# On-chip construction of the bf16 identity and attention masks from a compact fp32 mask load

A Trainium2 kernel in raw Bass, reviewed for correctness before it was run.

## The reference

~~~python
import numpy as np
import jax
import jax.numpy as jnp
def _softmax(x, axis=-1):
    return jax.nn.softmax(x, axis=axis)
def _gelu(x):
    return jax.nn.gelu(x, approximate=True)
def _silu(x):
    return jax.nn.silu(x)
def _sigmoid(x):
    return jax.nn.sigmoid(x)
def _layernorm(x, axis=-1, eps=1e-05):
    m = jnp.mean(x, axis=axis, keepdims=True)
    v = jnp.var(x, axis=axis, keepdims=True)
    return (x - m) / jnp.sqrt(v + eps)
def _scatter_add(tgt, idx, src, axis=0):
    return tgt.at[idx].add(src)
def _segment_sum(src, seg, n):
    return jax.ops.segment_sum(src, seg, n)
kernel_name = 'mk_macaron_d1_jaxref_r8_ecc560'
def setup_inputs(seed: int=0):
    np.random.seed(seed)
    _w = jnp.asarray
    def _L0_attn_setup():
        import jax, jax.numpy as jnp
        import numpy as np
        B, L, DM = (4, 256, 128)
        EXPAND, N, W = (2, 16, 4)
        DIN = EXPAND * DM
        def _ssm_fft_conv(x, log_dt, A_re, A_im, C_re, C_im, D_skip):
            Ll = x.shape[-1]
            dt = jnp.exp(log_dt)[:, None]
            A = A_re + 1j * A_im
            C = C_re + 1j * C_im
            dtA = dt * A
            dB = (jnp.exp(dtA) - 1.0) / A
            ell = jnp.arange(Ll, dtype=jnp.float32)
            vand = jnp.exp(dtA[:, :, None] * ell)
            K = 2.0 * jnp.real(jnp.einsum('hn,hnl->hl', C * dB, vand))
            n_fft = 2 * Ll
            y = jnp.fft.irfft(jnp.fft.rfft(x, n=n_fft) * jnp.fft.rfft(K, n=n_fft)[None], n=n_fft)[..., :Ll]
            return y + D_skip[None, :, None] * x
        key = jax.random.key(seed)
        ks = jax.random.split(key, 9)
        hidden_states = jax.random.normal(ks[0], (B, L, DM), dtype=jnp.float32)
        in_proj_w = jax.random.normal(ks[1], (2 * DIN, DM), dtype=jnp.float32) * 0.02
        conv_w = jax.random.normal(ks[2], (DIN, W), dtype=jnp.float32) * 0.2
        conv_b = jnp.zeros((DIN,), dtype=jnp.float32)
        out_proj_w = jax.random.normal(ks[3], (DM, DIN), dtype=jnp.float32) * 0.02
        log_dt = jax.random.uniform(ks[4], (DIN,), dtype=jnp.float32, minval=jnp.log(0.001), maxval=jnp.log(0.1))
        A_re = -0.5 * jnp.ones((DIN, N), dtype=jnp.float32)
        A_im = jnp.broadcast_to(jnp.pi * jnp.arange(N, dtype=jnp.float32), (DIN, N)).copy()
        C_re = jax.random.normal(ks[5], (DIN, N), dtype=jnp.float32) * 0.5
        C_im = jax.random.normal(ks[6], (DIN, N), dtype=jnp.float32) * 0.5
        D_skip = jax.random.normal(ks[7], (DIN,), dtype=jnp.float32)
        return {'hidden_states': hidden_states, 'in_proj_w': in_proj_w, 'conv_w': conv_w, 'conv_b': conv_b, 'out_proj_w': out_proj_w, 'log_dt': log_dt, 'A_re': A_re, 'A_im': A_im, 'C_re': C_re, 'C_im': C_im, 'D_skip': D_skip}
    _L0_attn_in = _L0_attn_setup()
    def _L0_ffn_setup():
        import jax, jax.numpy as jnp
        import numpy as np
        DIM = 128
        DEPTH = 2
        HEADS = 8
        DIM_HEAD = 64
        WINDOW = 64
        INNER = HEADS * DIM_HEAD
        HID = int(DIM * 4 * 2 / 3)
        B, N = (2, 1024)
        QK_SCALE = 8.0
        def shift_token(t):
            t1, t2 = jnp.split(t, 2, axis=-1)
            t2 = jnp.pad(t2, ((0, 0), (1, 0), (0, 0)))[:, :-1]
            return jnp.concatenate([t1, t2], axis=-1)
        def l2norm(t):
            return t / jnp.clip(jnp.linalg.norm(t, axis=-1, keepdims=True), 1e-12)
        def rotate_half(x):
            x1, x2 = jnp.split(x, 2, axis=-1)
            return jnp.concatenate([-x2, x1], axis=-1)
        def rotary_xpos(q, k):
            n = q.shape[-2]
            half_idx = jnp.arange(0, DIM_HEAD, 2, dtype=jnp.float32)
            inv_freq = 1.0 / 10000.0 ** (half_idx / DIM_HEAD)
            t = jnp.arange(n, dtype=jnp.float32)
            freqs = t[:, None] * inv_freq[None, :]
            freqs = jnp.concatenate([freqs, freqs], axis=-1)
            base = (half_idx + 0.4 * DIM_HEAD) / (1.4 * DIM_HEAD)
            power = (t - n // 2) / float(WINDOW // 2)
            scale = base[None, :] ** power[:, None]
            scale = jnp.concatenate([scale, scale], axis=-1)
            cos, sin = (jnp.cos(freqs), jnp.sin(freqs))
            q = q * cos * scale + rotate_half(q) * sin * scale
            k = k * cos / scale + rotate_half(k) * sin / scale
            return (q, k)
        def local_attention(q, k, v):
            b, h, n, d = q.shape
            w = n // WINDOW
            bq = q.reshape(b, h, w, WINDOW, d) * QK_SCALE
            bk = k.reshape(b, h, w, WINDOW, d)
            bv = v.reshape(b, h, w, WINDOW, d)
            def look_around(t):
                p = jnp.pad(t, ((0, 0), (0, 0), (1, 0), (0, 0), (0, 0)))
                return jnp.concatenate([p[:, :, :w], p[:, :, 1:]], axis=3)
            bk, bv = (look_around(bk), look_around(bv))
            bt = jnp.arange(n).reshape(w, WINDOW)
            btp = jnp.pad(bt, ((1, 0), (0, 0)), constant_values=-1)
            btk = jnp.concatenate([btp[:w], btp[1:]], axis=1)
            sim = jnp.einsum('bhwid,bhwjd->bhwij', bq, bk)
            i = bt[:, :, None]
            j = btk[:, None, :]
            mask = (i < j) | (i > j + WINDOW) | (j == -1)
            sim = jnp.where(mask, -jnp.finfo(sim.dtype).max, sim)
            attn = jax.nn.softmax(sim, axis=-1)
            out = jnp.einsum('bhwij,bhwjd->bhwid', attn, bv)
            return out.reshape(b, h, n, d)
        def _layer(x, wqkv, qs, ksc, wo, lg, lb, w1, b1, w2, b2):
            b, n, _ = x.shape
            h = shift_token(x)
            qkv = h @ wqkv
            q, k, v = jnp.split(qkv, 3, axis=-1)
            to_heads = lambda t: t.reshape(b, n, HEADS, DIM_HEAD).transpose(0, 2, 1, 3)
            q, k, v = (to_heads(q), to_heads(k), to_heads(v))
            q = l2norm(q) * qs
            k = l2norm(k) * ksc
            q, k = rotary_xpos(q, k)
            o = local_attention(q, k, v)
            o = o.transpose(0, 2, 1, 3).reshape(b, n, INNER)
            x = x + o @ wo
            h = shift_token(x)
            mu = h.mean(-1, keepdims=True)
            var = h.var(-1, keepdims=True)
            h = (h - mu) / jnp.sqrt(var + 1e-05) * lg + lb
            h = h @ w1 + b1
            a, g = jnp.split(h, 2, axis=-1)
            h = a * jax.nn.gelu(g, approximate=False)
            x = x + h @ w2 + b2
            return x
        key = jax.random.key(seed)
        ks = jax.random.split(key, 6)
        return {'x': jax.random.normal(ks[0], (B, N, DIM), jnp.float32), 'wqkv': jax.random.normal(ks[1], (DEPTH, DIM, 3 * INNER), jnp.float32) * 0.02, 'q_scale': jnp.ones((DEPTH, DIM_HEAD), jnp.float32), 'k_scale': jnp.ones((DEPTH, DIM_HEAD), jnp.float32), 'wo': jax.random.normal(ks[2], (DEPTH, INNER, DIM), jnp.float32) * 0.02, 'ln_g': jnp.ones((DEPTH, DIM), jnp.float32), 'ln_b': jnp.zeros((DEPTH, DIM), jnp.float32), 'w1': jax.random.normal(ks[3], (DEPTH, DIM, 2 * HID), jnp.float32) * 0.02, 'b1': jnp.zeros((DEPTH, 2 * HID), jnp.float32), 'w2': jax.random.normal(ks[4], (DEPTH, HID, DIM), jnp.float32) * 0.02, 'b2': jnp.zeros((DEPTH, DIM), jnp.float32)}
    _L0_ffn_in = _L0_ffn_setup()
    _d = {'L0_attn_hidden_states': _L0_attn_in['hidden_states'], 'L0_attn_in_proj_w': _L0_attn_in['in_proj_w'], 'L0_attn_conv_w': _L0_attn_in['conv_w'], 'L0_attn_conv_b': _L0_attn_in['conv_b'], 'L0_attn_out_proj_w': _L0_attn_in['out_proj_w'], 'L0_attn_log_dt': _L0_attn_in['log_dt'], 'L0_attn_A_re': _L0_attn_in['A_re'], 'L0_attn_A_im': _L0_attn_in['A_im'], 'L0_attn_C_re': _L0_attn_in['C_re'], 'L0_attn_C_im': _L0_attn_in['C_im'], 'L0_attn_D_skip': _L0_attn_in['D_skip'], 'L0_ffn_wqkv': _L0_ffn_in['wqkv'], 'L0_ffn_q_scale': _L0_ffn_in['q_scale'], 'L0_ffn_k_scale': _L0_ffn_in['k_scale'], 'L0_ffn_wo': _L0_ffn_in['wo'], 'L0_ffn_ln_g': _L0_ffn_in['ln_g'], 'L0_ffn_ln_b': _L0_ffn_in['ln_b'], 'L0_ffn_w1': _L0_ffn_in['w1'], 'L0_ffn_b1': _L0_ffn_in['b1'], 'L0_ffn_w2': _L0_ffn_in['w2'], 'L0_ffn_b2': _L0_ffn_in['b2']}
    _x0 = _d['L0_attn_hidden_states']
    _d['L0_attn_hidden_states'] = jax.random.normal(jax.random.fold_in(jax.random.key(seed), 1), (2, 1024, 128), dtype=_x0.dtype)
    del _x0
    return _d
def reference(L0_attn_hidden_states, L0_attn_in_proj_w, L0_attn_conv_w, L0_attn_conv_b, L0_attn_out_proj_w, L0_attn_log_dt, L0_attn_A_re, L0_attn_A_im, L0_attn_C_re, L0_attn_C_im, L0_attn_D_skip, L0_ffn_wqkv, L0_ffn_q_scale, L0_ffn_k_scale, L0_ffn_wo, L0_ffn_ln_g, L0_ffn_ln_b, L0_ffn_w1, L0_ffn_b1, L0_ffn_w2, L0_ffn_b2):
    def _L0_attn_ref(hidden_states, in_proj_w, conv_w, conv_b, out_proj_w, log_dt, A_re, A_im, C_re, C_im, D_skip):
        import jax, jax.numpy as jnp
        import numpy as np
        B, L, DM = (4, 256, 128)
        EXPAND, N, W = (2, 16, 4)
        DIN = EXPAND * DM
        def _ssm_fft_conv(x, log_dt, A_re, A_im, C_re, C_im, D_skip):
            Ll = x.shape[-1]
            dt = jnp.exp(log_dt)[:, None]
            A = A_re + 1j * A_im
            C = C_re + 1j * C_im
            dtA = dt * A
            dB = (jnp.exp(dtA) - 1.0) / A
            ell = jnp.arange(Ll, dtype=jnp.float32)
            vand = jnp.exp(dtA[:, :, None] * ell)
            K = 2.0 * jnp.real(jnp.einsum('hn,hnl->hl', C * dB, vand))
            n_fft = 2 * Ll
            y = jnp.fft.irfft(jnp.fft.rfft(x, n=n_fft) * jnp.fft.rfft(K, n=n_fft)[None], n=n_fft)[..., :Ll]
            return y + D_skip[None, :, None] * x
        b, l, d = hidden_states.shape
        xz = jnp.einsum('bld,ed->bel', hidden_states, in_proj_w)
        x, z = jnp.split(xz, 2, axis=1)
        xp = jnp.pad(x, ((0, 0), (0, 0), (W - 1, 0)))
        x = jax.lax.conv_general_dilated(xp, conv_w[:, None, :], window_strides=(1,), padding='VALID', dimension_numbers=('NCH', 'OIH', 'NCH'), feature_group_count=x.shape[1])
        x = jax.nn.silu(x + conv_b[None, :, None])
        x = _ssm_fft_conv(x, log_dt, A_re, A_im, C_re, C_im, D_skip)
        x = x * jax.nn.silu(z)
        out = jnp.einsum('bel,de->bld', x, out_proj_w)
        return out
    def _L0_ffn_ref(x, wqkv, q_scale, k_scale, wo, ln_g, ln_b, w1, b1, w2, b2):
        import jax, jax.numpy as jnp
        import numpy as np
        DIM = 128
        DEPTH = 2
        HEADS = 8
        DIM_HEAD = 64
        WINDOW = 64
        INNER = HEADS * DIM_HEAD
        HID = int(DIM * 4 * 2 / 3)
        B, N = (2, 1024)
        QK_SCALE = 8.0
        def shift_token(t):
            t1, t2 = jnp.split(t, 2, axis=-1)
            t2 = jnp.pad(t2, ((0, 0), (1, 0), (0, 0)))[:, :-1]
            return jnp.concatenate([t1, t2], axis=-1)
        def l2norm(t):
            return t / jnp.clip(jnp.linalg.norm(t, axis=-1, keepdims=True), 1e-12)
        def rotate_half(x):
            x1, x2 = jnp.split(x, 2, axis=-1)
            return jnp.concatenate([-x2, x1], axis=-1)
        def rotary_xpos(q, k):
            n = q.shape[-2]
            half_idx = jnp.arange(0, DIM_HEAD, 2, dtype=jnp.float32)
            inv_freq = 1.0 / 10000.0 ** (half_idx / DIM_HEAD)
            t = jnp.arange(n, dtype=jnp.float32)
            freqs = t[:, None] * inv_freq[None, :]
            freqs = jnp.concatenate([freqs, freqs], axis=-1)
            base = (half_idx + 0.4 * DIM_HEAD) / (1.4 * DIM_HEAD)
            power = (t - n // 2) / float(WINDOW // 2)
            scale = base[None, :] ** power[:, None]
            scale = jnp.concatenate([scale, scale], axis=-1)
            cos, sin = (jnp.cos(freqs), jnp.sin(freqs))
            q = q * cos * scale + rotate_half(q) * sin * scale
            k = k * cos / scale + rotate_half(k) * sin / scale
            return (q, k)
        def local_attention(q, k, v):
            b, h, n, d = q.shape
            w = n // WINDOW
            bq = q.reshape(b, h, w, WINDOW, d) * QK_SCALE
            bk = k.reshape(b, h, w, WINDOW, d)
            bv = v.reshape(b, h, w, WINDOW, d)
            def look_around(t):
                p = jnp.pad(t, ((0, 0), (0, 0), (1, 0), (0, 0), (0, 0)))
                return jnp.concatenate([p[:, :, :w], p[:, :, 1:]], axis=3)
            bk, bv = (look_around(bk), look_around(bv))
            bt = jnp.arange(n).reshape(w, WINDOW)
            btp = jnp.pad(bt, ((1, 0), (0, 0)), constant_values=-1)
            btk = jnp.concatenate([btp[:w], btp[1:]], axis=1)
            sim = jnp.einsum('bhwid,bhwjd->bhwij', bq, bk)
            i = bt[:, :, None]
            j = btk[:, None, :]
            mask = (i < j) | (i > j + WINDOW) | (j == -1)
            sim = jnp.where(mask, -jnp.finfo(sim.dtype).max, sim)
            attn = jax.nn.softmax(sim, axis=-1)
            out = jnp.einsum('bhwij,bhwjd->bhwid', attn, bv)
            return out.reshape(b, h, n, d)
        def _layer(x, wqkv, qs, ksc, wo, lg, lb, w1, b1, w2, b2):
            b, n, _ = x.shape
            h = shift_token(x)
            qkv = h @ wqkv
            q, k, v = jnp.split(qkv, 3, axis=-1)
            to_heads = lambda t: t.reshape(b, n, HEADS, DIM_HEAD).transpose(0, 2, 1, 3)
            q, k, v = (to_heads(q), to_heads(k), to_heads(v))
            q = l2norm(q) * qs
            k = l2norm(k) * ksc
            q, k = rotary_xpos(q, k)
            o = local_attention(q, k, v)
            o = o.transpose(0, 2, 1, 3).reshape(b, n, INNER)
            x = x + o @ wo
            h = shift_token(x)
            mu = h.mean(-1, keepdims=True)
            var = h.var(-1, keepdims=True)
            h = (h - mu) / jnp.sqrt(var + 1e-05) * lg + lb
            h = h @ w1 + b1
            a, g = jnp.split(h, 2, axis=-1)
            h = a * jax.nn.gelu(g, approximate=False)
            x = x + h @ w2 + b2
            return x
        for l in range(DEPTH):
            x = _layer(x, wqkv[l], q_scale[l], k_scale[l], wo[l], ln_g[l], ln_b[l], w1[l], b1[l], w2[l], b2[l])
        return x
    x = L0_attn_hidden_states
    x = x + 0.5 * _L0_ffn_ref(_layernorm(x, axis=-1), L0_ffn_wqkv, L0_ffn_q_scale, L0_ffn_k_scale, L0_ffn_wo, L0_ffn_ln_g, L0_ffn_ln_b, L0_ffn_w1, L0_ffn_b1, L0_ffn_w2, L0_ffn_b2)
    x = x + _L0_attn_ref(_layernorm(x, axis=-1), L0_attn_in_proj_w, L0_attn_conv_w, L0_attn_conv_b, L0_attn_out_proj_w, L0_attn_log_dt, L0_attn_A_re, L0_attn_A_im, L0_attn_C_re, L0_attn_C_im, L0_attn_D_skip)
    x = x + 0.5 * _L0_ffn_ref(_layernorm(x, axis=-1), L0_ffn_wqkv, L0_ffn_q_scale, L0_ffn_k_scale, L0_ffn_wo, L0_ffn_ln_g, L0_ffn_ln_b, L0_ffn_w1, L0_ffn_b1, L0_ffn_w2, L0_ffn_b2)
    return x
_drawn_inputs = setup_inputs
def setup_inputs(seed=0):
    import zlib
    import numpy as np
    out = dict(_drawn_inputs(seed))
    spreads = {'L0_attn_conv_b': (0.0, 0.8),
     'L0_attn_A_re': (-0.5, 0.6),
     'L0_ffn_q_scale': (1.0, 0.6),
     'L0_ffn_k_scale': (1.0, 0.6),
     'L0_ffn_ln_g': (1.0, 0.6),
     'L0_ffn_ln_b': (0.0, 0.8),
     'L0_ffn_b1': (0.0, 0.8),
     'L0_ffn_b2': (0.0, 0.1)}
    factors = {'L0_attn_in_proj_w': 8.0,
     'L0_attn_conv_w': 8.0,
     'L0_attn_out_proj_w': 8.0,
     'L0_attn_log_dt': 64.0,
     'L0_attn_A_im': 64.0,
     'L0_attn_C_re': 64.0,
     'L0_attn_C_im': 64.0,
     'L0_attn_D_skip': 8.0,
     'L0_ffn_wqkv': 3.356,
     'L0_ffn_wo': 3.345,
     'L0_ffn_w1': 5.294,
     'L0_ffn_w2': 5.208}
    for name, (base, spread) in spreads.items():
        noise = np.random.default_rng([zlib.crc32(name.encode()), seed]).standard_normal(out[name].shape)
        drawn = base * np.exp(spread * noise) if base else spread * noise
        out[name] = jnp.asarray(drawn.astype(out[name].dtype))
    for name, factor in factors.items():
        out[name] = (out[name] * factor).astype(out[name].dtype)
    return out
~~~

## The kernel before

This version passed the check below.

Parts that the change does not touch are left out, as marked.

~~~python
from contextlib import ExitStack
import numpy as np
import concourse.bass as bass
from concourse import mybir
F32 = mybir.dt.float32
BF16 = mybir.dt.bfloat16
ALU = mybir.AluOpType
ACT = mybir.ActivationFunctionType
AX = mybir.AxisListType
P = 128
B, N = 2, 1024
T = B * N
TILES = T // P
SEQ_TILES = N // P
CHUNK = 512
CHUNKS = T // CHUNK
D = 128
H, DH = 8, 64
INNER = H * DH
WIN = 64
DEPTH = 2
HID = D * 4 * 2 // 3
HB = [(f, min(P, HID - f)) for f in range(0, HID, P)]
EPS = 1e-5
MASKED = -1e38
C_ID, C_CEN, C_ONE, C_FLAG, C_W = 0, P, 2 * P, 3 * P, 3 * P + TILES
NPAR = 10
INITS = 8
DIN, NS = 2 * D, 16
GC = P // NS
GR = DIN // GC
TV = list(range(16)) + [16 * a for a in range(8)] + [16 * a + 1 for a in range(8)] + [P]
NTV = len(TV)
SEL = 2 * P - GC
TRING = 2
ARENA = 37920
MIX_LOADS = 8
PI_A = 6.28125
PI_B = float(np.float32(np.round((2 * np.pi - PI_A) * 2 ** 20) / 2 ** 20))
PI_C = float(np.float32(2 * np.pi - PI_A - PI_B))
PI_IN = 3.1415925
MAGIC = 1.5 * 2 ** 23
T_BANKS = 2
def bc(ap, shape):
    return ap.to_broadcast(list(shape))
def build(nc, ins, kpad, out):
    with ExitStack() as ctx:
        def sb(name, shape, dt=F32):
            return ctx.enter_context(nc.sbuf_tensor(name, shape, dt))
        def sem(name):
            return ctx.enter_context(nc.semaphore(name))
        consts = sb("consts", [P, C_W])
        ident = consts[:, C_ID:C_ID + P]
        center = consts[:, C_CEN:C_CEN + P]
        ones = consts[:, C_ONE:C_ONE + P]
        flag = consts[:, C_FLAG:C_FLAG + TILES]
        ident_bf = sb("ident_bf", [P, P], BF16)
        masks = sb("masks", [P, TILES, P], BF16)
        par = sb("par", [P, NPAR])
        x_main = sb("x_main", [P, T])
# ... lines 61 to 66 left out
        exp_half = sb("exp_half", [P, TILES])
        kT = sb("kT", [P, 4, 4, WIN])
        v = [sb(f"v{i}", [P, H, DH + 1]) for i in range(2)]
        vmix = [sb(f"vmix{i}", [P, H, DH + 1]) for i in range(2)]
        ssum = sb("ssum", [P, 2 * H])
        smax = sb("smax", [P, 2 * H])
        rn = sb("rn", [P, 2 * H])
        mx = sb("mx", [P, H])
        rsum = sb("rsum", [P, H])
        vare = sb("vare", [P, TILES])
        rstd = sb("rstd", [P, TILES])
        arena = sb("arena", [P, ARENA])
        def carver(at):
            def take(*shape):
                nonlocal at
                n = int(np.prod(shape))
                ap = arena[:, at:at + n]
                at += n
                assert at <= ARENA, at
                names = "abcde"[:len(shape)]
                if len(shape) > 1:
                    ap = ap.rearrange(f"p ({' '.join(names)}) -> p {' '.join(names)}",
                                      **{k: v_ for k, v_ in zip(names, shape)})
                return ap
            return take
        common = 2 * CHUNK + CHUNK
        take = carver(0)
        sqf = take(2, CHUNK)
        diag = take(4, P)
        rot_a = take(DEPTH, TILES, 2, DH)
        rot_b = take(DEPTH, TILES, 2, DH)
        raw_c = take(SEQ_TILES, 2, DH)
        raw_s = take(SEQ_TILES, 2, DH)
        qks = take(DEPTH, 2, DH)
        hs = [take(P) for _ in range(2)]
        sq = take(2 * INNER)
        t1 = take(2 * INNER)
        t2 = take(2 * INNER)
        qkn = take(2 * INNER)
        qT = take(4, P)
        subt = take(2, 4, P)
        prob = take(2, 4, P)
        pT = take(2, 4, P)
        on = take(H, DH)
        oT = take(4, P)
        hsh = take(2, CHUNK)
        y = take(T)
        gel = take(2, CHUNK)
        hid = take(2, CHUNK)
        take = carver(common)
        v_t = take(2, GR, P)
        g_t = take(2, GR, P)
        xs = take(2, TILES, P)
        ysb = xs.rearrange("p a b c -> p (a b c)").rearrange("p (h t) -> p h t", t=TILES)
        x_tok = take(DIN, TILES)
        zs1 = take(T)
        zs = [xb[:, 1:1 + T], zs1]
        toep = take(TRING, GC, P)
        w_t = take(2, GR, NTV)
        ust = take(2, GR, TILES)
        sh = take(2, GR, TILES)
        rbd = take(2, 2, 4, GC, TILES)
        tmp = sqf
        yz = rbd.rearrange("p a b c d e -> p (a b c d e)").rearrange("p (a b) -> p a b", a=4)
        ipw = take(2 * DIN)
        opw = take(2, D)
        sel = take(SEL)
        tv = take(NTV)
        blockd = take(GC)
        early = rbd.rearrange("p a b c d e -> p (a b c d e)")
        cw, ipk = (early[:, i * 4 * DIN:(i + 1) * 4 * DIN].rearrange("p (k h) -> p k h", k=4) for i in range(2))
        prm = take(5, GR)
        chp = take(4)
        early = sh.rearrange("p a b c -> p (a b c)")
        sm = early[:, 0:12 * GR].rearrange("p (i g) -> p i g", g=GR)
        ca = early[:, 16 * GR:32 * GR].rearrange("p (c g a) -> p c g a", c=2, g=GR)
        kp = ust.rearrange("p a b c -> p (a b c)")[:, 0:4 * P].rearrange("p (a t) -> p a t", a=2)
        pre = [x_tok.rearrange("p a b -> p (a b)"), xs.rearrange("p a b c -> p (a b c)")]
        bank = [ctx.enter_context(nc.psum_tensor(f"bank{i}", [P, CHUNK], F32)) for i in range(8)]
        QK = [bank[0], bank[1]]
        SC = [bank[2], bank[3]]
        TB = [bank[4], bank[5]]
        OB = [bank[6], bank[7]]
        WO = bank[7][:, 384:512]
        s_const = sem("s_const")
        s_raw = sem("s_raw")
        s_x = sem("s_x")
        s_wa = sem("s_wa")
        s_wf = sem("s_wf")
        s_rot = sem("s_rot")
        s_init = sem("s_init")
        s_hs = sem("s_hs")
        s_qk = sem("s_qk")
        s_sq = sem("s_sq")
        s_t12 = sem("s_t12")
        s_ss = sem("s_ss")
        s_ssm = sem("s_ssm")
        s_rn = sem("s_rn")
        s_add = sem("s_add")
        s_qkn = sem("s_qkn")
        s_T = sem("s_T")
        s_Tf = sem("s_Tf")
        s_sc = sem("s_sc")
        s_mx = sem("s_mx")
        s_sub = sem("s_sub")
        s_exp = sem("s_exp")
        s_pv = sem("s_pv")
        s_vm = sem("s_vm")
        s_rs = sem("s_rs")
        s_on = sem("s_on")
        s_wo = sem("s_wo")
        s_res = sem("s_res")
        s_hsh = sem("s_hsh")
        s_cen = sem("s_cen")
        s_csb = sem("s_csb")
        s_sqf = sem("s_sqf")
# ... lines 183 to 227 left out
        K_SLOT = {(0, 0): 0, (1, 0): 1, (1, 1): 2, (0, 1): 3}
        def xa_count(layers, m):
            return (layers + 2 * m + 1) * CHUNKS
        def t_before(s):
            return 3 + 6 * (s - 2)
        def t_base(lx):
            return lx * (6 * TILES)
        def steps(eng, step):
            step(0, 0)
# ... lines 237 to 244 left out
        def live(s, lag):
            return not isinstance(s, int) or 0 <= s - lag < TILES
        def t_uses(s):
            if isinstance(s, int) and s < 2:
# ... lines 249 to 253 left out
            else:
                names = ["qT", "kT", "pT0", "pT1", "v", "oT"]
                first, par_ = t_before(s), 1
            return {n: (first + j, (par_ + j) % 2) for j, n in enumerate(names)}
        def col(t, width=P):
            return bass.ds(t * P, width)
        def attention_pe(pe, lx):
            pe.wait_ge(s_wa, (lx + 1) * 32)
            base, tb = lx * TILES, t_base(lx)
            def take(uses, name):
                n, b = uses[name]
                if not isinstance(n, int) or n >= T_BANKS:
                    pe.wait_ge(s_Tf, tb + n - 1)
                return TB[b]
            def step(s, p):
                uses = t_uses(s)
                if live(s, 1):
                    pe.wait_ge(s_qkn, base + s)
                    for name, o in (("qT", 0), ("kT", INNER)):
                        bk = take(uses, name)
                        for j in range(4):
                            last = pe.transpose(bk[:, j * P:(j + 1) * P], qkn[:, o + j * P:o + (j + 1) * P], ident)
                        last.then_inc(s_T, 1)
                if live(s, 0):
# ... lines 278 to 284 left out
                if live(s, 2):
                    pe.wait_ge(s_exp, base + s - 1)
                    for r in range(2):
                        bk = take(uses, f"pT{r}")
                        for j in range(4):
                            last = pe.transpose(bk[:, j * P:(j + 1) * P], prob[:, r, j, :], ident)
                        last.then_inc(s_T, 1)
                if live(s, 1):
# ... lines 293 to 296 left out
                    for r in range(2):
                        pe.matmul(SC[r][:, :], ident_bf[:, :],
                                  bc(masks[:, bass.ds(s - 1, 1), :], (P, 4, P)),
                                  start=True, stop=False, skip_group_check=True)
                    for hb in range(4):
                        for w in range(2):
                            ka = K_SLOT[(q, 0)]
                            kb = K_SLOT[(q, 1)] if w else K_SLOT[(1 - q, 1)]
                            for r in range(2):
                                last = pe.matmul(
                                    SC[r][WIN * w:WIN * (w + 1), hb * P:(hb + 1) * P],
                                    qT[DH * r:DH * (r + 1), hb, WIN * w:WIN * (w + 1)],
                                    kT[DH * r:DH * (r + 1), hb, ka:kb + 1:kb - ka, :],
                                    start=False, stop=True, skip_group_check=True)
                    last.then_inc(s_sc, 1)
                if live(s, 2):
# ... lines 313 to 317 left out
                    for h in range(H):
                        for w, vv in ((0, vmix[p]), (1, v[p])):
                            last = pe.matmul(OB[h // 4][WIN * w:WIN * (w + 1), (h % 4) * 65:(h % 4 + 1) * 65],
                                             pT[:, h % 2, h // 2, WIN * w:WIN * (w + 1)], vv[:, h, :],
                                             start=True, stop=True, skip_group_check=True)
                    last.then_inc(s_pv, 1)
# ... lines 324 to 327 left out
                if live(s, 2):
                    pe.wait_ge(s_on, base + s - 1)
                    bk = take(uses, "oT")
                    for j in range(4):
                        last = pe.transpose(bk[:, j * P:(j + 1) * P],
                                            on[:, 2 * j:2 * j + 2, :].rearrange("p a b -> p (a b)"), ident)
                    last.then_inc(s_T, 1)
                    pe.wait_ge(s_Tf, tb + uses["oT"][0] + 1)
# ... lines 336 to 385 left out
        def attention_dve(dve, lx, l):
# ... lines 387 to 394 left out
            def step(s, p):
                if live(s, 0):
# ... lines 397 to 403 left out
                    for j in range(2):
# ... lines 405 to 408 left out
                        dve.tensor_tensor(o2[:, :, 0:32], src[:, :, 32:64], bc(tbb[:, :, j, 0:32], (P, H, 32)), ALU.mult)
                        dve.tensor_tensor(o2[:, :, 32:64], src[:, :, 0:32], bc(tbb[:, :, j, 32:64], (P, H, 32)),
                                          ALU.mult).then_inc(s_t12, 1)
                    dve.wait_ge(s_sq, base + s + 1)
# ... lines 413 to 423 left out
                if live(s, 1):
# ... lines 425 to 427 left out
                    for r in range(2):
                        last = dve.tensor_tensor(subt[:, r, :, :], SC[r][:, :].rearrange("p (h d) -> p h d", d=P),
                                                 bc(mx[:, 4 * r:4 * r + 4].unsqueeze(2), (P, 4, P)), ALU.subtract)
                    last.then_inc(s_sub, 1)
                if live(s, 2):
# ... lines 433 to 438 left out
                    for g in range(2):
                        ob = OB[g][:, 0:260].rearrange("p (h d) -> p h d", h=4)
                        last = dve.tensor_tensor(on[:, 4 * g:4 * g + 4, :], ob[:, :, 0:64],
                                                 bc(rsum[:, 4 * g:4 * g + 4].unsqueeze(2), (P, 4, DH)), ALU.mult)
                    last.then_inc(s_on, 1)
                    dve.wait_ge(s_wo, base + s - 1)
# ... lines 445 to 453 left out
        def attention_pool(pool, lx):
            base, tb = lx * TILES, t_base(lx)
            def step(s, p):
# ... lines 457 to 461 left out
                if live(s, 0):
# ... lines 463 to 467 left out
                    pool.tensor_tensor(qkn[:, :].rearrange("p (h d) -> p h d", d=DH),
                                       t1[:, :].rearrange("p (h d) -> p h d", d=DH),
                                       bc(rn[:, :].unsqueeze(2), (P, 2 * H, DH)), ALU.mult).then_inc(s_qkn, 1)
            steps(pool, step)
        def shift_dve(dve, n, src, ready):
# ... lines 473 to 520 left out
        def norm_dve(dve, n, dst, off, gb):
# ... lines 522 to 524 left out
            for c in range(CHUNKS):
                k = n * CHUNKS + c
                if c:
                    dve.wait_ge(s_rb, k)
                dve.tensor_tensor(diag[:, :, :], bc(ident.unsqueeze(1), (P, 4, P)),
                                  bc(rstd[:, 4 * c:4 * c + 4].unsqueeze(2), (P, 4, P)), ALU.mult).then_inc(s_diag, 1)
                dve.wait_ge(s_rb, k + 1)
                dve.wait_ge(s_csb, k + 1)
# ... lines 533 to 541 left out
        FB = len(HB)
        def up(c):
            return 2 * (c % 2)
        def ffn_pe(pe, lx, n, m):
            pe.wait_ge(s_wf, (lx + 1) * (16 * (FB + 2)))
# ... lines 547 to 579 left out
                act.wait_ge(s_ag, kb + u + 1)
                if u > 1:
                    act.wait_ge(s_hid, kb + u - 1)
                act.activation(gel[0:w, u % 2, :], bank[2 * (u % 2) + 1][0:w, :], ACT.Gelu,
                               bias=par[0:w, 7 + f:8 + f]).then_inc(s_gel, 1)
        def ffn_dve(dve, lx):
            kb = lx * (CHUNKS * FB)
            def finish(c):
                dve.wait_ge(s_down, kb + (c + 1) * FB)
                sl = slice(1 + c * CHUNK, 1 + (c + 1) * CHUNK)
                dve.scalar_tensor_tensor(out=xa[:, sl], in0=bank[6 + c % 2][:, :], scalar=par[:, 2:3],
                                         in1=xb[:, sl], op0=ALU.add, op1=ALU.add).then_inc(s_xa, 1)
            for u in range(CHUNKS * FB):
                c, f = divmod(u, FB)
                _, w = HB[f]
                dve.wait_ge(s_gel, kb + u + 1)
                if u > 1:
                    dve.wait_ge(s_down, kb + u - 1)
                dve.scalar_tensor_tensor(out=hid[0:w, u % 2, :], in0=bank[2 * (u % 2)][0:w, :],
                                         scalar=par[0:w, 4 + f:5 + f], in1=gel[0:w, u % 2, :],
                                         op0=ALU.add, op1=ALU.mult).then_inc(s_hid, 1)
                if f == 0 and c:
                    finish(c - 1)
            finish(CHUNKS - 1)
        def layer_norm_index(m, l):
            return 4 * m + 1 + l
        def outer(m):
            return 4 * m
        def main_ready(m):
            return lambda c: (s_x, 16) if m == 0 else (s_mix, CHUNKS)
        def rotary_dve(dve, m):
            dve.wait_ge(s_raw, 48 * (m + 1))
            for l in range(DEPTH):
                for half in range(B):
                    t = slice(half * SEQ_TILES, (half + 1) * SEQ_TILES)
                    for tab, raw, to, fro in ((rot_a, raw_c, slice(0, DH), slice(0, DH)),
                                              (rot_b, raw_s, slice(0, 32), slice(32, 64)),
                                              (rot_b, raw_s, slice(32, 64), slice(0, 32))):
                        last = dve.tensor_tensor(tab[:, l, t, :, to], raw[:, :, :, to],
                                                 bc(qks[:, l, :, fro].unsqueeze(1), (P, SEQ_TILES, 2, to.stop - to.start)),
                                                 ALU.mult)
            last.then_inc(s_rot, 1)
            dve.wait_ge(s_rot, m + 1)
        def macaron_pe(pe, m):
            norm_pe(pe, outer(m), x_main, False, main_ready(m))
            with pe.Fori(0, DEPTH) as l:
                lx = l + DEPTH * m
                attention_pe(pe, lx)
                norm_pe(pe, layer_norm_index(m, l), xb, True, None, n_plain=1 + 2 * m - 0)
                ffn_pe(pe, lx, layer_norm_index(m, l), m)
        def macaron_act(act, m):
            norm_act(act, outer(m), xa, 1)
            with act.Fori(0, DEPTH) as l:
                lx = l + DEPTH * m
                attention_act(act, lx)
                norm_act(act, layer_norm_index(m, l), y, 0)
                ffn_act(act, lx)
        def macaron_dve(dve, m):
            rotary_dve(dve, m)
            norm_dve(dve, outer(m), xa, 1, None)
            with dve.Fori(0, DEPTH) as l:
# ... lines 641 to 658 left out
        NMIX = outer(0) + 3
        def mixer_pe(pe):
# ... lines 661 to 663 left out
            for g in range(GR):
                q, half = g % (P // GC), g // (P // GC)
                last = pe.matmul(bank[7][:, half * P:(half + 1) * P], sel[:, P - GC - GC * q:2 * P - GC - GC * q],
                                 g_t[:, 0, g, :], start=(q == 0), stop=(q == P // GC - 1), skip_group_check=True)
            last.then_inc(s_kk, 1)
            for c in range(2):
                pe.wait_ge(s_row, c + 1)
                row = pre[1].rearrange("p (g t) -> p g t", g=GR)
                for k in range(GR // 4):
# ... lines 673 to 675 left out
                    for j in range(4):
                        last = pe.transpose(bank[n % 2][:, j * P:(j + 1) * P], row[:, 4 * k + j, :], ident)
                    last.then_inc(s_vt, 1)
            pe.wait_ge(s_ve, 2 * (GR // 4))
            norm_pe(pe, NMIX, x_main, False, lambda c: (s_mac, 1))
            pe.wait_ge(s_ipk, 1)
            u = 0
# ... lines 683 to 702 left out
            for blk in range(2):
                for c in range(CHUNKS):
# ... lines 705 to 708 left out
                    for j in range(4):
                        last = pe.transpose(bank[2 + n % 2][:, j * P:(j + 1) * P], xs[:, blk, 4 * c + j, :], ident)
                    last.then_inc(s_xt, 1)
            pe.wait_ge(s_xe, 2 * CHUNKS)
# ... lines 713 to 723 left out
            for q in range(GR // 4):
# ... lines 725 to 727 left out
                for j in range(4):
                    g = 4 * q + j
                    pe.wait_ge(s_toep[g % TRING], 16 * (g // TRING + 1))
                    for c in range(2):
                        pe.matmul(bank[6 + q % 2][:, j * P:(j + 1) * P], g_t[:, c, g, :],
                                  rbd[:, q % 2, c, j, :, :].rearrange("p h t -> p (h t)"),
                                  start=(c == 0), stop=False, skip_group_check=True)
                    for hh in range(GC):
                        last = pe.matmul(bank[6 + q % 2][:, j * P + hh * TILES:j * P + (hh + 1) * TILES],
                                         toep[:, g % TRING, hh, :], x_tok[:, g * GC + hh, :],
                                         start=False, stop=True, skip_group_check=True)
                    last.then_inc(s_yg, 1)
            pe.wait_ge(s_ye, GR // 4)
# ... lines 741 to 748 left out
            for c in range(CHUNKS):
                for blk in range(2):
# ... lines 751 to 753 left out
                    for j in range(4):
                        last = pe.transpose(bank[n % 2][:, j * P:(j + 1) * P],
                                            ysb[:, blk * P:(blk + 1) * P, 4 * c + j], ident)
                    last.then_inc(s_yt, 1)
                if c:
# ... lines 759 to 795 left out
        def mixer_dve(dve):
            linked = [0]
            def link(ins):
                linked[0] += 1
                ins.then_inc(s_link, 1)
                dve.wait_ge(s_link, linked[0])
            dve.wait_ge(s_mc, 16 * MIX_LOADS)
# ... lines 803 to 805 left out
            a_re, a_im, c_re, c_im = (prm[:, i, :] for i in range(1, 5))
            dve.tensor_tensor(ipk, cw, bc(ipw[:, 0:DIN].unsqueeze(1), (P, 4, DIN)), ALU.mult).then_inc(s_ipk, 1)
            dve.wait_ge(s_dt, 1)
            dve.tensor_tensor(ar, dt, a_re, ALU.mult)
# ... lines 810 to 812 left out
            kk = pre[1][:, n_t:2 * n_t]
            tvb = bc(tv.unsqueeze(1), (P, GR, NTV))
            dve.tensor_tensor(gt(pre[0][:, 0:n_t]), bc(ar.unsqueeze(2), (P, GR, NTV)), tvb, ALU.mult).then_inc(s_tr, 1)
            link(dve.tensor_tensor(gt(ph), bc(ai.unsqueeze(2), (P, GR, NTV)), tvb, ALU.mult))
            for c, quarter in ((1, 0.0), (0, 0.25)):
                r = wf[:, c, :]
# ... lines 819 to 830 left out
            link(dve.tensor_tensor(w_t.rearrange("p c g t -> p c (g t)"), w_t.rearrange("p c g t -> p c (g t)"),
                                   bc(pre[0][:, 0:n_t].unsqueeze(1), (P, 2, n_t)), ALU.mult))
            w1r, w1i = w_t[:, 0, :, 1], w_t[:, 1, :, 1]
            s_ = lambda i: sm[:, i, :]
# ... lines 835 to 856 left out
            war, wai = w_t[:, 0, :, 16:24], w_t[:, 1, :, 16:24]
            b8 = lambda i: bc(s_(i).unsqueeze(2), (P, GR, 8))
            x8 = [pre[0][:, i * GR * 8:(i + 1) * GR * 8].rearrange("p (g a) -> p g a", g=GR) for i in range(2)]
            tt(ca[:, 0, :, :], b8(6), war, ALU.mult)
# ... lines 861 to 864 left out
            link(tt(ca[:, 1, :, :], ca[:, 1, :, :], x8[1], ALU.add))
            def outer_product(out, ar_, ai_, imag, negate=False):
                o4 = out.rearrange("p g (a b) -> p g a b", b=16)
                t4 = pre[0].rearrange("p (g a b) -> p g a b", g=GR, b=16)
                lo = lambda ap, k: bc(ap[:, k, :].unsqueeze(2), (P, 8, 16))
                wb = w_t[:, :, :, 0:16]
                shape = (P, GR, 8, 16)
                left = lambda ap: bc(ap.unsqueeze(3), shape)
                right = lambda c: bc(wb[:, c, :, :].unsqueeze(2), shape)
                tt(o4, left(ar_), right(1 if imag else 0), ALU.mult)
                link(tt(t4, left(ai_), right(0 if imag else 1), ALU.mult))
                of, tf = out.rearrange("p g t -> p (g t)"), pre[0]
                if negate:
                    return dve.scalar_tensor_tensor(out=of, in0=of, scalar=-1.0, in1=tf, op0=ALU.mult, op1=ALU.subtract)
                return tt(of, of, tf, ALU.add if imag else ALU.subtract)
            outer_product(g_t[:, 0, :, :], ca[:, 0, :, :], ca[:, 1, :, :], False).then_inc(s_g, 1)
            dve.wait_ge(s_g, 1)
            link(outer_product(g_t[:, 1, :, :], ca[:, 0, :, :], ca[:, 1, :, :], True, True))
# ... lines 883 to 894 left out
            for n in range(2 * (GR // 4)):
# ... lines 896 to 900 left out
                tt(t4, bank[4 + n % 2][:, :].rearrange("p (g h t) -> p g h t", g=4, h=GC),
                   bc(blockd.unsqueeze(1).unsqueeze(3), (P, 4, GC, TILES)), ALU.mult).then_inc(s_um, 1)
                dve.wait_ge(s_um, n + 1)
                dve.tensor_reduce(ust[:, c, 4 * q:4 * q + 4, :], t4.rearrange("p g h t -> p g t h"), AX.X,
                                  ALU.add).then_inc(s_ur, 1)
            dve.wait_ge(s_ur, 2 * (GR // 4))
            u5 = ust.rearrange("p c g (b j) -> p c g b j", b=B)
            wr = bc(w_t[:, 0, :, NTV - 1].unsqueeze(1).unsqueeze(3), (P, 2, GR, B))
            wi = bc(w_t[:, 1, :, NTV - 1].unsqueeze(2), (P, GR, B))
            pa = tmp[:, 0, 0:2 * GR * B].rearrange("p (c g b) -> p c g b", c=2, g=GR)
            pb = tmp[:, 1, 0:2 * GR * B].rearrange("p (c g b) -> p c g b", c=2, g=GR)
            for j in range(1, SEQ_TILES):
                tt(pa, u5[:, :, :, :, j - 1], wr, ALU.mult)
                tt(pb[:, 0], u5[:, 1, :, :, j - 1], wi, ALU.mult)
# ... lines 915 to 919 left out
            dve.memset(s6[:, :, :, 0:1], 0.0)
            link(dve.tensor_copy(s6[:, :, :, 1:SEQ_TILES],
                                 ust.rearrange("p c g (b j) -> p (c g) b j", b=B)[:, :, :, 0:SEQ_TILES - 1]))
            for q in range(GR // 4):
                if q > 1:
                    dve.wait_ge(s_yg, 4 * (q - 1))
                for c in range(2):
                    tt(rbd[:, q % 2, c], bc(sh[:, c, 4 * q:4 * q + 4, :].unsqueeze(2), (P, 4, GC, TILES)),
                       bc(blockd.unsqueeze(1).unsqueeze(3), (P, 4, GC, TILES)), ALU.mult).then_inc(s_r, 1)
            def residual(c):
                dve.wait_ge(s_op, c + 1)
                xm = x_main[:, c * CHUNK:(c + 1) * CHUNK]
                tt(xm, xm, bank[2 + c % 2][:, :], ALU.add).then_inc(s_mix, 1)
            for n in range(2 * CHUNKS):
                c, blk = divmod(n, 2)
                dve.wait_ge(s_yt, n + 1)
                if blk == 0 and c > 1:
                    dve.wait_ge(s_op, c - 1)
                tt(yz[:, 2 * (c % 2) + blk, :], bank[n % 2][:, :], zs[blk][:, c * CHUNK:(c + 1) * CHUNK],
                   ALU.mult).then_inc(s_yz, 1)
                if blk and c:
                    residual(c - 1)
            residual(CHUNKS - 1)
        def mixer_pool(pool):
            norm_pool(pool, NMIX)
        def mixer_sync(sp):
            sp.wait_ge(s_mac, 1)
            for dst, name in ((prm, "prm"), (tv, "tv"), (blockd, "blockd"), (sel, "sel"), (ipw, "ipw"), (opw, "opw"),
                              (cw, "cw"), (chp, "chp")):
                sp.dma_start(dst, ins[name]).then_inc(s_mc, 16)
            sp.wait_ge(s_kp, 1)
            sp.dma_start(kpad.rearrange("(a p) t -> p a t", p=P), kp).then_inc(s_kd, 16)
            sp.wait_ge(s_kd, 16)
            for g in range(GR):
                if g >= TRING:
                    sp.wait_ge(s_yg, g - TRING + 1)
                src = bass.AP(tensor=kpad.tensor, offset=kpad.offset + g * GC * 2 * P, ap=[[1, P], [2 * P, GC], [1, P]])
                sp.dma_start(toep[:, g % TRING, :, :], src).then_inc(s_toep[g % TRING], 16)
        block = ctx.enter_context(nc.Block())
        @block.sync
        def _(sp):
            sp.dma_start(consts[:, :], ins["consts"]).then_inc(s_const, 16)
            sp.dma_start(x_main[:, :], ins["x"]).then_inc(s_x, 16)
            sp.dma_start(ident_bf[:, :], ins["ident_bf"]).then_inc(s_const, 16)
            sp.dma_start(masks[:, :, :], ins["masks"]).then_inc(s_const, 16)
            def rotary_loads():
                sp.dma_start(raw_c, ins["rot_c"]).then_inc(s_raw, 16)
                sp.dma_start(raw_s, ins["rot_s"]).then_inc(s_raw, 16)
                sp.dma_start(qks, ins["qks"]).then_inc(s_raw, 16)
            rotary_loads()
            for lx in range(2 * DEPTH):
                l = lx % DEPTH
                if lx:
                    sp.wait_ge(s_wo, lx * TILES)
                sp.dma_start(wqkv[:, :], ins["wqkv"][l]).then_inc(s_wa, 16)
                sp.dma_start(wo[:, :, :], ins["wo"][l].rearrange("(j p) n -> p j n", p=P)).then_inc(s_wa, 16)
                if lx:
                    sp.wait_ge(s_xa, xa_count(lx, (lx - 1) // DEPTH))
                sp.dma_start(w1[:, :], ins["w1"][l]).then_inc(s_wf, 16)
                for f, (at, w) in enumerate(HB):
                    sp.dma_start(w2[0:w, f, :], ins["w2"][l][at:at + w, :]).then_inc(s_wf, 16)
                sp.dma_start(par[:, :], ins["par"][l]).then_inc(s_wf, 16)
                if lx == DEPTH:
                    mixer_sync(sp)
                    sp.wait_ge(s_mix, CHUNKS)
                    rotary_loads()
            sp.wait_ge(s_mac, 2)
            sp.dma_start(out, x_main[:, :]).then_inc(s_out, 16)
            sp.wait_ge(s_out, 16)
        @block.gpsimd
        def _(pool):
            pool.memset(exp_half[:, :], -0.5).then_inc(s_init, 1)
            pool.memset(xa[:, 0:1], 0.0).then_inc(s_init, 1)
            pool.memset(xb[:, 0:1], 0.0).then_inc(s_init, 1)
            pool.memset(kT[:, :, :, :], 0.0).then_inc(s_init, 1)
            for i in range(2):
                pool.memset(v[i][:, :, :], 1.0).then_inc(s_init, 1)
                pool.memset(vmix[i][:, :, :], 0.0).then_inc(s_init, 1)
            pool.wait_ge(s_init, INITS)
            pool.wait_ge(s_const, 16 * 3)
            macaron_pool(pool, 0)
            mixer_pool(pool)
            macaron_pool(pool, 1)
        @block.scalar
        def _(act):
            act.wait_ge(s_init, INITS)
            macaron_act(act, 0)
            mixer_act(act)
            macaron_act(act, 1)
        @block.vector
        def _(dve):
            dve.wait_ge(s_const, 16 * 3)
            dve.wait_ge(s_init, INITS)
            macaron_dve(dve, 0)
            mixer_dve(dve)
            macaron_dve(dve, 1)
        @block.tensor
        def _(pe):
            pe.wait_ge(s_const, 16 * 3)
            macaron_pe(pe, 0)
            mixer_pe(pe)
            macaron_pe(pe, 1)
def shape_constants():
    consts = np.zeros((P, C_W), np.float32)
    consts[:, C_ID:C_ID + P] = np.eye(P)
    consts[:, C_CEN:C_CEN + P] = np.eye(P) - 1.0 / P
    consts[:, C_ONE:C_ONE + P] = 1.0
    flag = np.ones(TILES)
    flag[::SEQ_TILES] = 0
    consts[:, C_FLAG:] = flag
    import ml_dtypes
    bf16 = ml_dtypes.bfloat16
    i = np.arange(WIN)[:, None]
    j = np.arange(WIN)[None, :]
    own, older = i >= j, j >= i
    keep = np.zeros((TILES, P, P), bool)
    keep[:, 0:WIN, 0:WIN], keep[:, 0:WIN, WIN:] = own, older
    keep[:, WIN:, 0:WIN], keep[:, WIN:, WIN:] = older, own
    keep[::SEQ_TILES, 0:WIN, WIN:] = False
    masks = np.where(keep, 0.0, MASKED).transpose(1, 0, 2).astype(bf16)
    half = np.arange(0, DH, 2, dtype=np.float32)
    inv = np.float32(1.0) / np.power(np.float32(10000.0), half / np.float32(DH)).astype(np.float32)
    t = np.arange(N, dtype=np.float32)
    fr = (t[:, None] * inv[None, :]).astype(np.float32).astype(np.float64)
    base = (half.astype(np.float64) + 0.4 * DH) / (1.4 * DH)
    sc = base[None, :] ** ((t - N // 2) / float(WIN // 2))[:, None].astype(np.float64)
    cos, sin = np.cos(fr), np.sin(fr)
    qk_scale = 8.0
    c = np.stack([np.tile(cos * sc, 2) * qk_scale, np.tile(cos / sc, 2)], 1)
    s = np.stack([np.concatenate([-sin * sc, sin * sc], 1) * qk_scale, np.concatenate([-sin / sc, sin / sc], 1)], 1)
    lay = lambda a: np.ascontiguousarray(a.astype(np.float32).reshape(SEQ_TILES, P, 2, DH).transpose(1, 0, 2, 3))
    blockd = (np.arange(P)[:, None] // NS == np.arange(GC)).astype(np.float32)
    sel = np.zeros((P, SEL), np.float32)
    sel[:, P - GC:P] = blockd
    tvs = np.ascontiguousarray(np.broadcast_to(np.array(TV, np.float32), (P, NTV)))
    return dict(blockd=blockd, sel=sel, tv=tvs, consts=consts, ident_bf=np.eye(P).astype(bf16), masks=np.ascontiguousarray(masks), rot_c=lay(c), rot_s=lay(s))
def kernel(**inputs):
    import concourse.bacc as bacc
    from concourse.bass_utils import run_bass_kernel_spmd
    a = {k.replace("L0_", ""): np.asarray(v) for k, v in inputs.items()}
    f32 = np.float32
    arrays = shape_constants()
    arrays["x"] = np.ascontiguousarray(a["attn_hidden_states"].reshape(T, D).T)
    arrays["wqkv"] = a["ffn_wqkv"]
    arrays["wo"] = a["ffn_wo"]
    arrays["w1"] = a["ffn_w1"]
    arrays["w2"] = a["ffn_w2"]
    qk = np.stack([a["ffn_q_scale"], a["ffn_k_scale"]], 1)
    arrays["qks"] = np.ascontiguousarray(np.broadcast_to(qk, (P, DEPTH, 2, DH)))
    pp = np.zeros((DEPTH, P, NPAR), f32)
    for l in range(DEPTH):
        pp[l, :, 0], pp[l, :, 1], pp[l, :, 2] = a["ffn_ln_g"][l], a["ffn_ln_b"][l], a["ffn_b2"][l]
        for g in range(2):
            for f, (at, w) in enumerate(HB):
                pp[l, :w, 4 + 3 * g + f] = a["ffn_b1"][l, g * HID + at:g * HID + at + w]
    arrays["par"] = pp
    rows = lambda z: z.reshape(GR, P).T
    arrays["prm"] = np.stack([rows(np.repeat(a["attn_log_dt"][:, None], NS, 1))]
                             + [rows(a["attn_" + k]) for k in ("A_re", "A_im", "C_re", "C_im")], 1)
    arrays["ipw"] = a["attn_in_proj_w"].T
    arrays["opw"] = a["attn_out_proj_w"].T.reshape(2, P, D).transpose(1, 0, 2)
    arrays["cw"] = np.broadcast_to(a["attn_conv_w"].T, (P, 4, DIN))
    arrays["chp"] = np.concatenate([a["attn_conv_b"].reshape(2, P).T, a["attn_D_skip"].reshape(2, P).T], 1)
    nc = bacc.Bacc("TRN2", target_bir_lowering=False, num_devices=1)
    aps, feeds = {}, {}
    for name, arr in arrays.items():
        arr = np.ascontiguousarray(arr)
        feeds["in_" + name] = arr
        aps[name] = nc.dram_tensor("in_" + name, arr.shape, mybir.dt.from_np(arr.dtype), kind="ExternalInput").ap()
    out = nc.dram_tensor("out_x", (P, T), F32, kind="ExternalOutput").ap()
    kpad = nc.dram_tensor("kpad", (DIN, 2 * P), F32, kind="Internal").ap()
    build(nc, aps, kpad, out)
    got = run_bass_kernel_spmd(nc, [feeds], core_ids=[0]).results[0]["out_x"]
    return np.ascontiguousarray(got.T).reshape(B, N, D)
~~~

## The change

The kernel used to load a bf16 identity and sixteen bf16 mask tiles from DRAM. It now loads only the two distinct mask patterns in fp32, one for the first tile of a sequence and one for every other tile. VectorE casts the fp32 identity into `ident_bf` and expands the two patterns into the sixteen slots of `masks`. A new semaphore `s_mask` tells TensorE that both bf16 tables are ready, and the `s_const` waits drop from three loads to two.

~~~diff
--- before.py
+++ after.py
@@ -97,8 +97,9 @@
         rot_b = take(DEPTH, TILES, 2, DH)
         raw_c = take(SEQ_TILES, 2, DH)
         raw_s = take(SEQ_TILES, 2, DH)
         qks = take(DEPTH, 2, DH)
+        raw_m = take(2, P)
         hs = [take(P) for _ in range(2)]
         sq = take(2 * INNER)
         t1 = take(2 * INNER)
         t2 = take(2 * INNER)
@@ -148,8 +149,9 @@
         TB = [bank[4], bank[5]]
         OB = [bank[6], bank[7]]
         WO = bank[7][:, 384:512]
         s_const = sem("s_const")
+        s_mask = sem("s_mask")
         s_raw = sem("s_raw")
         s_x = sem("s_x")
         s_wa = sem("s_wa")
         s_wf = sem("s_wf")
@@ -606,8 +608,14 @@
         def outer(m):
             return 4 * m
         def main_ready(m):
             return lambda c: (s_x, 16) if m == 0 else (s_mix, CHUNKS)
+        def masks_dve(dve):
+            dve.tensor_copy(ident_bf[:, :], ident)
+            for t in range(0, TILES, SEQ_TILES):
+                dve.tensor_copy(masks[:, t, :], raw_m[:, 0, :])
+                last = dve.tensor_copy(masks[:, t + 1:t + SEQ_TILES, :], bc(raw_m[:, 1:2, :], (P, SEQ_TILES - 1, P)))
+            last.then_inc(s_mask, 1)
         def rotary_dve(dve, m):
             dve.wait_ge(s_raw, 48 * (m + 1))
             for l in range(DEPTH):
                 for half in range(B):
@@ -959,10 +967,9 @@
         @block.sync
         def _(sp):
             sp.dma_start(consts[:, :], ins["consts"]).then_inc(s_const, 16)
             sp.dma_start(x_main[:, :], ins["x"]).then_inc(s_x, 16)
-            sp.dma_start(ident_bf[:, :], ins["ident_bf"]).then_inc(s_const, 16)
-            sp.dma_start(masks[:, :, :], ins["masks"]).then_inc(s_const, 16)
+            sp.dma_start(raw_m, ins["masks"]).then_inc(s_const, 16)
             def rotary_loads():
                 sp.dma_start(raw_c, ins["rot_c"]).then_inc(s_raw, 16)
                 sp.dma_start(raw_s, ins["rot_s"]).then_inc(s_raw, 16)
                 sp.dma_start(qks, ins["qks"]).then_inc(s_raw, 16)
@@ -995,9 +1002,9 @@
             for i in range(2):
                 pool.memset(v[i][:, :, :], 1.0).then_inc(s_init, 1)
                 pool.memset(vmix[i][:, :, :], 0.0).then_inc(s_init, 1)
             pool.wait_ge(s_init, INITS)
-            pool.wait_ge(s_const, 16 * 3)
+            pool.wait_ge(s_const, 32)
             macaron_pool(pool, 0)
             mixer_pool(pool)
             macaron_pool(pool, 1)
         @block.scalar
@@ -1007,16 +1014,18 @@
             mixer_act(act)
             macaron_act(act, 1)
         @block.vector
         def _(dve):
-            dve.wait_ge(s_const, 16 * 3)
+            dve.wait_ge(s_const, 32)
+            masks_dve(dve)
             dve.wait_ge(s_init, INITS)
             macaron_dve(dve, 0)
             mixer_dve(dve)
             macaron_dve(dve, 1)
         @block.tensor
         def _(pe):
-            pe.wait_ge(s_const, 16 * 3)
+            pe.wait_ge(s_const, 32)
+            pe.wait_ge(s_mask, 1)
             macaron_pe(pe, 0)
             mixer_pe(pe)
             macaron_pe(pe, 1)
 def shape_constants():
@@ -1026,18 +1035,16 @@
     consts[:, C_ONE:C_ONE + P] = 1.0
     flag = np.ones(TILES)
     flag[::SEQ_TILES] = 0
     consts[:, C_FLAG:] = flag
-    import ml_dtypes
-    bf16 = ml_dtypes.bfloat16
     i = np.arange(WIN)[:, None]
     j = np.arange(WIN)[None, :]
     own, older = i >= j, j >= i
-    keep = np.zeros((TILES, P, P), bool)
+    keep = np.zeros((2, P, P), bool)
     keep[:, 0:WIN, 0:WIN], keep[:, 0:WIN, WIN:] = own, older
     keep[:, WIN:, 0:WIN], keep[:, WIN:, WIN:] = older, own
-    keep[::SEQ_TILES, 0:WIN, WIN:] = False
-    masks = np.where(keep, 0.0, MASKED).transpose(1, 0, 2).astype(bf16)
+    keep[0, 0:WIN, WIN:] = False
+    masks = np.where(keep, 0.0, MASKED).transpose(1, 0, 2).astype(np.float32)
     half = np.arange(0, DH, 2, dtype=np.float32)
     inv = np.float32(1.0) / np.power(np.float32(10000.0), half / np.float32(DH)).astype(np.float32)
     t = np.arange(N, dtype=np.float32)
     fr = (t[:, None] * inv[None, :]).astype(np.float32).astype(np.float64)
@@ -1051,9 +1058,9 @@
     blockd = (np.arange(P)[:, None] // NS == np.arange(GC)).astype(np.float32)
     sel = np.zeros((P, SEL), np.float32)
     sel[:, P - GC:P] = blockd
     tvs = np.ascontiguousarray(np.broadcast_to(np.array(TV, np.float32), (P, NTV)))
-    return dict(blockd=blockd, sel=sel, tv=tvs, consts=consts, ident_bf=np.eye(P).astype(bf16), masks=np.ascontiguousarray(masks), rot_c=lay(c), rot_s=lay(s))
+    return dict(blockd=blockd, sel=sel, tv=tvs, consts=consts, masks=np.ascontiguousarray(masks), rot_c=lay(c), rot_s=lay(s))
 def kernel(**inputs):
     import concourse.bacc as bacc
     from concourse.bass_utils import run_bass_kernel_spmd
     a = {k.replace("L0_", ""): np.asarray(v) for k, v in inputs.items()}
~~~

## The check

The check is the build for the chip, then a run in the instruction-level simulator with its race detector on. The run must end, and the outputs must be finite and agree with the reference within bounds. The ways it can end:

A. it passes
B. a data race: two accesses to the same memory (SBUF, PSUM or DRAM) that nothing orders, a PSUM bank conflict among them
C. a semaphore race: a wait that different increments can meet, or an increment or clear that is not ordered with a wait and can change what the wait sees
D. deadlock or hang: instructions wait on each other for ever, whether the build finds the cycle, the simulator stops, or the run times out
E. NaN or inf turns up in an output or on the way
F. wrong values: finite, but they differ from the reference by more than the check allows
G. a read of memory that was never written or still holds another tile's data, or an access out of bounds
H. the build refuses the kernel: no space, an operand or instruction that the hardware rules do not allow, or a check of the builder such as low-precision accumulation
I. the chip stops the program with an error

## The review, before the run

**Ordering of the new tables.** `masks_dve` is the only writer of `ident_bf` and `masks`. The visible reader is TensorE, in the mask matmul of `attention_pe`. The writes sit behind `dve.wait_ge(s_const, 32)`, so the sources have landed. The last of five copies carries `last.then_inc(s_mask, 1)`, and TensorE executes `pe.wait_ge(s_mask, 1)` before any work. VectorE is a strict FIFO, and one increment on the last of several writes is the pattern the passing version already uses for `subt` with `s_sub` and `on` with `s_on`. The five outputs are disjoint, and VectorE is not seen reading either table, so no same-engine read-after-write arises.

**Semaphore counts.** `s_const` receives 16 from `consts` and 16 from `raw_m`, a total of exactly 32. The three visible waits, on GpSimd, VectorE and TensorE, were all lowered to 32. Because 32 is the full total, no partial mix of the two DMAs can satisfy them. ScalarE never waited on `s_const` and still does not. `s_mask` gets one increment outside every loop and one wait of 1.

**Deadlock.** SP issues `consts`, `x` and `raw_m` with no wait before them. VectorE needs only `s_const` before it raises `s_mask`. TensorE waits on both, and nothing earlier depends on TensorE. A leftover wait for 48 in an omitted line would hang, but none is visible.

**Arena space.** The attention carve is 1536 for `sqf` and `diag`, 8192 for the rotary tables, 2048 for `raw_c` and `raw_s`, and 256 for `qks`. `raw_m` therefore occupies 12032 to 12288. The later buffers shift by 256 and end at 26368, below `ARENA = 37920`. The SBUF allocation does not grow.

**Reuse of `raw_m`.** Nothing else in the attention carve overlaps it. In the mixer carve, `g_t` spans 9728 to 17920 and covers it. `g_t` is written by VectorE's `outer_product`, after `s_mc`, whose loads follow `s_mac`. The earlier VectorE reads are long finished. The second `rotary_loads` does not reload `raw_m`, and it is not needed again because `masks` and `ident_bf` are separate tensors that persist.

**Shifted attention buffers.** `hs` through `hid` now overlap slightly different mixer buffers. This is the place that deserves the least trust, because part of the mixer code is omitted. The visible gates do not depend on the exact overlap. `mixer_sync` waits for `s_mac`, `mixer_dve` waits for all eight mixer loads, and macaron 1 starts from `s_mix` reaching `CHUNKS` and from rotary loads issued after it. The PE and ACT intermediates feed results that these counts cover.

**Coverage and layout.** For `t` of 0 and 8, slot `t` is filled from pattern 0, and slots `t + 1` to `t + 7` from pattern 1. All sixteen slots are written. On the host, `keep[0, 0:WIN, WIN:] = False` marks pattern 0 as the first tile, matching the old `keep[::SEQ_TILES, ...]`. The transpose gives `[P, 2, P]`, equal to the shape of `raw_m`, and both sides of the DMA are fp32.

**Operands.** `bc(raw_m[:, 1:2, :], (P, SEQ_TILES - 1, P))` broadcasts a middle dimension of one, as the existing `bc(masks[:, bass.ds(s - 1, 1), :], (P, 4, P))` does. An fp32 to bf16 `tensor_copy` is an ordinary VectorE cast between SBUF operands, with no accumulation. The Trainium skill's "VectorE: DVE Perf Modes" page lists a second port for such copies. Sharing that port with the GpSimd memsets costs time only.

**Numerics.** The identity is exact in bf16. `-1e38` is finite in fp32 and in bf16, and a slightly different rounding of it cannot matter, since exp of the difference is still zero.

**Host names.** `ident_bf` is gone from `arrays` and from the loads. `ml_dtypes` has no visible use left.

Chances: A 92%, B 3%, C 1%, D 1%, E 0.5%, F 1%, G 0.5%, H 1%, I 0%.
Forecast: A

## The result

The version passed the check.

## Which parts matter

Each of these was run through the same check:

- the change without its part at lines 1018 to 1031 (from `pe.wait_ge(s_const, 16 * 3)`) of the kernel before: deadlocked ("DeadlockException: Deadlock detected! / simulate(): machine quiescent with 12 timeline(s) still parked — deadlock: /   core 0 I-1499: parked on SemWait { wait: SyncWait { sync_type: semaphore, id: 133, ant_name: Some("s_var"), wait_mode: sem_ge_imm, wait_value: Some(4), wait_reg: None }, receive_overhead_ns: 7 }")

## Why

The change passes because three things agree: the semaphore totals, the order between the table writes and their reader, and the place of `raw_m` in the arena.

**The totals.** `s_const` used to receive three increments of 16: `consts`, `ident_bf` and `masks`. It now receives two, from the `consts` load and from `sp.dma_start(raw_m, ins["masks"]).then_inc(s_const, 16)`. The total is 32. All three printed waits, on GpSimd, VectorE and TensorE, became `wait_ge(s_const, 32)`. Since 32 is the full total, the wait is met only when both transfers are complete.

The run with a part left out decides how much this matters. That part, lines 1018 to 1031, holds the TensorE wait together with the removed `ml_dtypes` lines of the host code. Without it, TensorE keeps `pe.wait_ge(s_const, 16 * 3)`.

In code order, SP issues both transfers at the head of its block with no wait before them. TensorE's wait for 48 is its first instruction, ahead of `macaron_pe(pe, 0)`. The semaphore stops at 32, so no instruction still to come can meet that wait, and TensorE never starts. The tool reported a deadlock with 12 timelines parked. The one it names waits for `s_var` to reach 4. The setter of `s_var` is in lines left out, so its link to the stalled TensorE is inferred, though it fits.

**The tables.** VectorE writes `ident_bf` and `masks` in five copies after `dve.wait_ge(s_const, 32)`. The last one carries `last.then_inc(s_mask, 1)`, and TensorE executes `pe.wait_ge(s_mask, 1)` before all other work. Signalling only on the last of several VectorE writes is the form the passing version already used for `subt` and `on`.

Dropping `s_mask` alone is not run. Leaving that part out removed that wait too, but TensorE then stopped at the wait for 48, so that run says nothing about it. A longer path through `s_qkn` may also order the reader. The evidence does not settle whether `s_mask` is strictly needed.

**The arena.** `raw_m` takes columns 12032 to 12288, and the attention buffers now end at 26368, below `ARENA = 37920`. The mixer's `g_t` spans 9728 to 17920 and covers `raw_m`. This is harmless, because `masks_dve` reads `raw_m` only at the start, while the tables live in their own tensors and stay valid for the second pass. Re-expanding the masks before the second pass without reloading `raw_m` would have read mixer data (not run).

The buffers after `raw_m` moved by 256 columns against the mixer's carve. Part of the mixer code is left out, so the pass under the race detector is the evidence there.

**The values.** The loop takes `t` = 0 and 8. Slots 0 and 8 get pattern 0, and slots 1 to 7 and 9 to 15 get pattern 1, so all sixteen are written. On the host, `keep[0, 0:WIN, WIN:] = False` gives pattern 0 the missing earlier window, as `keep[::SEQ_TILES, ...]` did. Swapping the two patterns would mask a valid window in most tiles and admit a missing one at each sequence start (not run). Both sides of the DMA are fp32, and VectorE does the cast.

## On a chip

The pass shows agreement in the simulator only; no run on a chip is shown, and neither is a timing, so whether the smaller load saves time is open. The SBUF page says a VectorE copy in a 2-port mode and a GpSimd instruction block each other, so the new copies may delay the start-up memsets, a matter of time and not of values.

## The review in hindsight

The forecast was right. The step that decided it was counting `s_const` to "a total of exactly 32" and setting that against each printed wait, together with tracing `s_mask` from the last copy to TensorE's entry. Its remark that "A leftover wait for 48 in an omitted line would hang" names the slip that the run with a part left out then showed, in that run on the TensorE wait that is printed.

The weakest step is under "Shifted attention buffers": "The PE and ACT intermediates feed results that these counts cover" is asserted rather than worked through buffer by buffer. The review did name that place as the least trusted, and part of the code needed to close it is left out.

## What to carry to other kernels

When a change removes or merges loads that share a semaphore, recount the total and check every engine's wait against it. One wait left at the old total stopped the run with a part left out, and the report named a different semaphore, so begin from the counts. When data that DMA used to deliver is now built by an engine, the old DMA wait covers only the source, so look for what orders that engine's writes before the reader. The SBUF and DMA pages are not needed for this count, but the DMA page's rule that an intermediate value of a DMA semaphore does not tell which bytes have landed is a reason to wait for the full total.
